# A change to a kernel

A Trainium2 kernel in Tile for eight cores. Each change is traced through the code before it is run; then its result is given, and at the end why.

## The inputs

From the reference program:

~~~python
kernel_name = 'mk_metaformer_d1_conv_nchw384_r2_755444'
~~~

The reference program's inputs, by name, type and shape, before any split over the cores:

~~~text
x: bfloat16 [16, 192, 32, 32]
L0_conv_weight: bfloat16 [192, 1, 7, 7]
L0_ffn_W1: bfloat16 [768, 192]
L0_ffn_b1: bfloat16 [768]
L0_ffn_W2: bfloat16 [192, 768]
L0_ffn_b2: bfloat16 [192]
~~~

## The kernel

This version passes the check below. Lines that stand in the diff are not repeated here, as marked.

~~~python
import numpy as np
from concourse import mybir, bass
from concourse.expressions import smax, smin
from concourse.libnrt import PhysicalAddress
from concourse.replica_groups import get_dma_mask_from_physical, logical_to_physical_core_id
bf = mybir.dt.bfloat16
f32 = mybir.dt.float32
AF = mybir.ActivationFunctionType
OP = mybir.AluOpType
AX = mybir.AxisListType
G8 = [list(range(8))]
# ... lines 12 to 18 stand in the diff
    return PhysicalAddress.from_phys(logical_to_physical_core_id(q, node), node_id=node)
def kernel(tc, ins, outs):
    nc = tc.nc
    x, out = ins["x"], outs[0]
    wc, W1, b1, W2, b2 = (ins[k] for k in ("L0_conv_weight", "L0_ffn_W1", "L0_ffn_b1", "L0_ffn_W2", "L0_ffn_b2"))
# ... lines 24 to 338 stand in the diff
~~~

## The check

Each version is built for the chip and then run in the instruction-level simulator with its race detector on. The run must end, and the outputs must be finite and agree with the reference within bounds. A version can fail by a data race, a semaphore race, a deadlock, NaN or inf, wrong values, a read of memory that it has not written, or a refusal by the build. The simulator fills memory that was never written with NaN and refuses most reads of bytes that still belong to an earlier tile. Tile gives a tile its slot at its first write; tiles of one tag take their slots in the order in which the code first writes them, while other ready work may be reordered; a deadlock over slots is found when the kernel is built. The race detector takes semaphore waits and drains, with what follows from them, as order. Queue order serves between TensorE's matmuls and transposes, except in the row-tile case below; on another engine it does not order a compute instruction's write after an earlier compute instruction's read, whatever the distance. It also counts as data races, when nothing orders them, two engines on one PSUM bank and 32-partition quadrant, reads included; two matmuls from different row tiles of one tiling mode into one bank and quadrant; and two Pool instructions in which different Q7 cores both read or both write the same 16 partitions, the cores being counted from each operand's start partition. A wait on an engine's compute instruction covers its earlier compute instructions. Most reads of SBUF or PSUM bytes last written under another tensor's name are refused, padding included.

## Change 1, to the kernel above

~~~diff
--- before.py
+++ after.py
@@ -12,7 +12,6 @@
 EPS = 1e-5
 QB = 128.0
 QC = float(np.float32(128.0 - 1e-5))
-NG = 5
 def input_shard_spec():
     return {}
 def _loc(q, node):
@@ -24,315 +23,409 @@
     h = np.arange(768)
     oh1 = np.zeros((128, 6, 5), np.float32)
     for g in range(5):
-        m = (h // 153 == g).astype(np.float32) / (153 * 192)
-        oh1[:, :, g] = m.reshape(6, 128).T
+        oh1[:, :, g] = (h // 153 == g).astype(np.float32).reshape(6, 128).T
     ohT1 = np.stack([(h // 153 == g).astype(np.float32) for g in range(5)])
     val1 = (h < 765).astype(np.float32).reshape(6, 128).T.copy()
-    c = np.arange(192)
-    rows2 = np.full((128, 2), -1)
-    rows2[64:128, 0] = np.arange(64)
-    rows2[:, 1] = 64 + np.arange(128)
-    oh2 = np.zeros((128, 2, 5), np.float32)
-    ohT2 = np.zeros((5, 2, 128), np.float32)
-    val2 = np.zeros((128, 2), np.float32)
-    for p in range(128):
-        for t in range(2):
-            r = rows2[p, t]
-            if 0 <= r < 190:
-                oh2[p, t, r // 38] = 1.0 / (38 * 768)
-                ohT2[r // 38, t, p] = 1.0
-                val2[p, t] = 1.0
-    ind10 = np.zeros((120, 10), np.float32)
-    for p in range(120):
-        ind10[p, p // 12] = 1.0
-    pk = np.zeros((128, 30 + 10 + 6 + 2 + 10), np.float32)
-    pk[:, 0:30] = oh1.reshape(128, 30)
-    pk[:, 30:40] = oh2.reshape(128, 10)
-    pk[:, 40:46] = val1
-    pk[:, 46:48] = val2
-    pk[:120, 48:58] = ind10
-    pkT = np.concatenate([ohT1, ohT2.reshape(5, 256)], axis=1)
+    r2 = np.arange(192)
+    oh2 = np.zeros((96, 2, 5), np.float32)
+    for g in range(5):
+        oh2[:, :, g] = (r2 // 38 == g).astype(np.float32).reshape(2, 96).T
+    ohT2 = np.stack([(r2 // 38 == g).astype(np.float32) for g in range(5)])
+    val2 = (r2 < 190).astype(np.float32).reshape(2, 96).T.copy()
+    ind = np.zeros((112, 14), np.float32)
+    for p in range(112):
+        ind[p, p // 8] = 1.0
+    NB = 128 + 30 + 10 + 14
+    pb = np.zeros((128, NB), np.float32)
+    pb[:, 0:128] = np.eye(128)
+    pb[:, 128:158] = oh1.reshape(128, 30)
+    pb[:96, 158:168] = oh2.reshape(96, 10)
+    pb[:112, 168:182] = ind
+    pk = np.zeros((128, NB + 8), np.float32)
+    pk[:, 0:NB] = pb
+    pk[:, NB : NB + 6] = val1
+    pk[:96, NB + 6 : NB + 8] = val2
+    pkT = np.concatenate([ohT1, ohT2], axis=1)
+    mk = np.zeros((8, 9), np.float32)
+    mk3 = np.zeros((8, 3, 32), np.float32)
+    for p in range(8):
+        hf = p // 4
+        mk[p, 4 * hf : 4 * hf + 4] = 1.0
+        mk[p, 8] = 1.0 - hf
+        mk3[p, 0, 4 * hf : 4 * hf + 4] = 1.0
+        mk3[p, 1, 16:24] = 1.0
+        mk3[p, 2, 24:28] = 1.0
     t_pk = nc.inline_tensor(pk, name="tpk")
     t_pkT = nc.inline_tensor(pkT, name="tpkT")
-    t_id = nc.inline_tensor(np.eye(128, dtype=np.float32), name="tid")
-    wq = nc.dram_tensor("wq_scratch", [192, 19, 8], bf, kind="Internal")
+    t_mk = nc.inline_tensor(mk, name="tmk")
+    t_mk3 = nc.inline_tensor(mk3, name="tmk3")
+    t_mk2 = nc.inline_tensor(mk3[0, 1:3, 16:32].copy(), name="tmk2")
+    wq = nc.dram_tensor("wq_scratch", [192, 27, 8], bf, kind="Internal")
     with (
         tc.sbuf_pool(name="sb", bufs=1) as P1,
         tc.sbuf_pool(name="wk", bufs=2) as P2,
         tc.psum_pool(name="psC", bufs=1) as PC,
-        tc.psum_pool(name="psT", bufs=1) as PT,
         tc.psum_pool(name="psS", bufs=1) as PS,
-        tc.psum_pool(name="ps1", bufs=2) as PY1,
-        tc.psum_pool(name="ps2", bufs=1) as PY2,
+        tc.psum_pool(name="psM", bufs=4) as PM,
     ):
-        pid_s = nc.sync.partition_id()
-        start_s = smin(smax(4 * pid_s - 3, 0), 22)
-        pid_g = nc.gpsimd.partition_id()
-        eoff = smin(4 * pid_g, 3) + smax(4 * pid_g - 25, 0)
-        xr = P1.tile([120, 16, 16, 32], bf, name="xr")
-        for q in range(4):
-            for rr in range(10):
-                src = x[4 * q : 4 * q + 4, :, bass.ds(start_s + (9 - rr), 1), :].rearrange("b (g c) r w -> c (b g r) w", c=12)
-                nc.sync.dma_start(out=xr[12 * rr : 12 * rr + 12, 4 * q : 4 * q + 4].rearrange("c b g w -> c (b g) w"), in_=src)
-        wt = P1.tile([96, 2, 7, 7], bf, name="wt")
-        nc.scalar.dma_start(out=wt[:].rearrange("p t i j -> p t (i j)"), in_=wc[:, :, :, :].rearrange("(t p) o i j -> p t (o i j)", t=2))
+        def mm():
+            return PM.tile([128, 512], f32, name="mm")
+        def small():
+            return PS.tile([128, 512], f32, name="sm")
+        def place(e):
+            pid = e.partition_id()
+            half = (pid // 4).with_bounds(min_val=0, max_val=1)
+            rb = (pid % 4).with_bounds(min_val=0, max_val=3)
+            start = smin(smax(8 * rb - 3, 0), 18).with_bounds(min_val=0, max_val=18)
+            eoff = (6 + start - 8 * rb).with_bounds(min_val=0, max_val=6)
+            return pid, half, start, eoff
+        pid_s, half_s, start_s, eoff_s = place(nc.sync)
+        pid_g, half_g, start_g, eoff_g = place(nc.gpsimd)
+        wt = P1.tile([96, 2, 49], bf, name="wt")
+        nc.scalar.dma_start(out=wt[:], in_=wc[:, :, :, :].rearrange("(t p) o i j -> p t (o i j)", t=2))
+        pkt = P1.tile([128, NB + 8], f32, name="pkt")
+        nc.scalar.dma_start(out=pkt[:], in_=t_pk[:, :])
+        stg = P2.tile([128, 6144], bf, name="y1")
+        w1 = stg[:, 0:1152].rearrange("p (t c) -> p t c", t=6)
+        w2 = stg[0:96, 1152:2688].rearrange("p (t c) -> p t c", t=2)
+        sg1 = stg[:, 2688:3840].rearrange("p (t c) -> p t c", t=6)
+        sg2 = stg[0:96, 3840:5376].rearrange("p (t c) -> p t c", t=2)
+        nc.scalar.dma_start(out=w1, in_=W1[:, :].rearrange("(t p) c -> p t c", p=128))
+        nc.scalar.dma_start(out=w2, in_=W2[:, :].rearrange("(t p) c -> p t c", p=96))
+        pktT = P1.tile([5, 960], f32, name="pktT")
+        nc.scalar.dma_start(out=pktT[:], in_=t_pkT[:, :])
+        base3 = [9 * half_s, 9 * half_s + 3]
+        base1 = [2 * half_s + 6, 8 * half_s + 7]
+        xr = []
+        def load_x(q):
+            t = P2.tile([126, 4, 24, 32], bf, name="xr")
+            xr.append(t)
+            for c in range(8):
+                for b0, nb, sl in ((base3[q], 3, 0), (base1[q], 1, 3)):
+                    src = x[bass.ds(b0, nb), :, bass.ds(start_s, 14), :].rearrange("b (g c) r w -> c r (b g) w", c=8)[c]
+                    nc.sync.dma_start(out=t[c:112:8, sl : sl + nb].rearrange("p b g w -> p (b g) w"), in_=src)
+        load_x(0)
+        wpad = P1.tile([96, 2, 27, 8], bf, name="wpad")
+        nc.vector.memset(wpad[:], 0.0)
+        nc.vector.memset(wpad[:, :, 13:14, 7:8], 1.0)
+        T = P1.tile([126, 24, 8, 64], bf, name="T")
+        nc.vector.memset(T[0:112, 0:14], 0.0)
+        nc.gpsimd.memset(T[0:112, 14:24], 0.0)
+        wt4 = wt[:].rearrange("p t (i j) -> p t i j", j=7)
         wa = P1.tile([96, 2, 7, 7], f32, name="wa")
         wb = P1.tile([96, 2, 7, 7], f32, name="wb")
-        wpad = P1.tile([96, 2, 19, 8], bf, name="wpad")
-        nc.vector.memset(wpad[:], 0.0)
-        nc.vector.memset(wpad[:, :, 9:10, 7:8], 1.0)
+        wc4 = P1.tile([96, 2, 7, 7], f32, name="wc4")
         for i in range(7):
-            nc.vector.tensor_tensor(wa[:, :, i, :], wt[:, :, i, :], wt[:, :, :, 6 - i], OP.add)
+            nc.vector.tensor_tensor(wa[:, :, i, :], wt4[:, :, i, :], wt4[:, :, :, 6 - i], OP.add)
         for i in range(7):
             nc.vector.tensor_copy(wb[:, :, i, :], wa[:, :, :, 6 - i])
-        wc4 = P1.tile([96, 2, 7, 7], f32, name="wc4")
         for i in range(7):
             nc.vector.tensor_tensor(wc4[:, :, i, :], wa[:, :, i, :], wb[:, :, :, 6 - i], OP.add)
-        nc.vector.tensor_scalar(wpad[:, :, 6:13, 0:7], wc4[:], 0.25, None, OP.mult)
-        nc.scalar.dma_start(out=wq[:, :, :].rearrange("(t p) e d -> p t (e d)", t=2), in_=wpad[:].rearrange("p t e d -> p t (e d)"))
-        T = P1.tile([120, 16, 12, 32], bf, name="T")
-        nc.gpsimd.memset(T[:], 0.0)
-        for cc_ in range(12):
-            src = wq[:, bass.ds(eoff, 13), :].rearrange("(g c) e d -> c g (e d)", c=12)[cc_]
-            base = bass.AP(tensor=src.tensor, offset=src.offset, ap=[[8, 10], [12 * 152, 16], [1, 32]])
-            nc.gpsimd.dma_start(out=T[cc_:120:12, :, cc_, :], in_=base)
-        pkt = P1.tile([128, 58], f32, name="pkt")
-        nc.scalar.dma_start(out=pkt[:], in_=t_pk[:, :])
-        pktT = P1.tile([5, 1024], f32, name="pktT")
-        nc.scalar.dma_start(out=pktT[:], in_=t_pkT[:, :])
-        idf = P1.tile([128, 128], f32, name="idf")
-        nc.scalar.dma_start(out=idf[:], in_=t_id[:, :])
-        idb = P1.tile([128, 128], bf, name="idb")
-        nc.vector.tensor_copy(idb[:], idf[:])
-        ind = P1.tile([120, 10], bf, name="ind")
-        nc.vector.tensor_copy(ind[:], pkt[0:120, 48:58])
-        nhalf = P1.tile([128, 10], f32, name="nhalf")
-        nc.gpsimd.memset(nhalf[:], -0.5)
-        ones1 = P1.tile([1, 128], f32, name="ones1")
-        nc.gpsimd.memset(ones1[:], 1.0)
-        w1 = P1.tile([128, 6, 192], bf, name="w1")
-        nc.scalar.dma_start(out=w1[:], in_=W1[:, :].rearrange("(t p) c -> p t c", p=128))
-        w2 = P1.tile([128, 2, 768], bf, name="w2")
-        nc.vector.memset(w2[0:64, 0, :], 0.0)
-        nc.scalar.dma_start(out=w2[64:128, 0, :], in_=W2[0:64, :])
-        nc.scalar.dma_start(out=w2[:, 1, :], in_=W2[64:192, :])
-        b1c = P1.tile([128, 6], f32, name="b1c")
-        b2c = P1.tile([128, 2], f32, name="b2c")
-        nc.vector.memset(b2c[:], 0.0)
-        with nc.allow_non_contiguous_dma(reason="bias columns"):
-            nc.gpsimd.dma_start(out=b1c[:], in_=b1[:].rearrange("(t p) -> p t", p=128))
-            nc.gpsimd.dma_start(out=b2c[64:128, 0:1], in_=b2[0:64].rearrange("(p o) -> p o", o=1))
-            nc.gpsimd.dma_start(out=b2c[:, 1:2], in_=b2[64:192].rearrange("(p o) -> p o", o=1))
-        rs1 = P1.tile([128, 6], f32, name="rs1")
-        nc.vector.tensor_reduce(rs1[:], w1[:], AX.X, OP.add)
-        rs2 = P1.tile([128, 2], f32, name="rs2")
-        nc.vector.tensor_reduce(rs2[:], w2[:], AX.X, OP.add)
-        pm = PS.tile([128, 512], f32, name="sm")
-        for t in range(6):
-            nc.tensor.matmul(pm[0:5, 0:1], lhsT=pkt[:, 5 * t : 5 * t + 5], rhs=rs1[:, t : t + 1], start=(t == 0), stop=(t == 5))
-        gm = P1.tile([5, 2], f32, name="gm")
-        nc.vector.tensor_copy(gm[:, 0:1], pm[0:5, 0:1])
-        for t in range(2):
-            nc.tensor.matmul(pm[0:5, 1:2], lhsT=pkt[:, 30 + 5 * t : 35 + 5 * t], rhs=rs2[:, t : t + 1], start=(t == 0), stop=(t == 1))
-        nc.vector.tensor_copy(gm[:, 1:2], pm[0:5, 1:2])
-        nm = P1.tile([128, 8], f32, name="nm")
-        pm2 = PS.tile([128, 512], f32, name="sm")
-        for t in range(6):
-            nc.tensor.matmul(pm2[:, t : t + 1], lhsT=pktT[:, 128 * t : 128 * t + 128], rhs=gm[:, 0:1], start=True, stop=True)
-        for t in range(2):
-            nc.tensor.matmul(pm2[:, 6 + t : 7 + t], lhsT=pktT[:, 768 + 128 * t : 896 + 128 * t], rhs=gm[:, 1:2], start=True, stop=True)
-        nc.vector.tensor_scalar(nm[:], pm2[:, 0:8], -1.0, None, OP.mult)
-        sg1 = P1.tile([128, 6, 192], bf, name="sg1")
-        for t in range(6):
-            nc.scalar.activation(sg1[:, t, :], w1[:, t, :], AF.Sign, bias=nm[:, t : t + 1], scale=pkt[:, 40 + t : 41 + t])
-        sg2 = P1.tile([128, 2, 768], bf, name="sg2")
-        for t in range(2):
-            nc.scalar.activation(sg2[:, t, :], w2[:, t, :], AF.Sign, bias=nm[:, 6 + t : 7 + t], scale=pkt[:, 46 + t : 47 + t])
-        W1A = P1.tile([128, 768], bf, name="W1A")
-        W1B = P1.tile([128, 768], bf, name="W1B")
-        nc.vector.memset(W1B[64:128, :], 0.0)
-        W2T = P1.tile([128, 6, 2, 128], bf, name="W2T")
-        for part in range(2):
-            for half in range(2):
-                pt = PT.tile([128, 4, 128], bf, name="pt")
-                for j in range(3):
-                    t = half * 3 + j
-                    if part == 0:
-                        nc.tensor.transpose(pt[:, j, :], sg1[:, t, 0:128], idb[:])
-                    else:
-                        nc.tensor.transpose(pt[0:64, j, :], sg1[:, t, 128:192], idb[:])
-                n = 128 if part == 0 else 64
-                dst = W1A if part == 0 else W1B
-                nc.vector.tensor_copy(dst[0:n, half * 384 : half * 384 + 384], pt[0:n, 0:3, :].rearrange("p j f -> p (j f)"))
-        for hh in range(2):
-            for half in range(2):
-                pt = PT.tile([128, 4, 128], bf, name="pt")
-                for j in range(3):
-                    k = half * 3 + j
-                    nc.tensor.transpose(pt[:, j, :], sg2[:, hh, 128 * k : 128 * k + 128], idb[:])
-                nc.vector.tensor_copy(W2T[:, half * 3 : half * 3 + 3, hh, :], pt[:, 0:3, :])
-        xh = P1.tile([120, 4, 16, 38, 4], bf, name="xh")
-        for q in range(4):
-            nc.gpsimd.memset(xh[:, q, :, 0:3, :], 0.0)
-            nc.gpsimd.memset(xh[:, q, :, 35:38, :], 0.0)
-        xA = P1.tile([128, 16, 128], bf, name="xA")
-        tX = P1.tile([128, 2, 16, 128], bf, name="tX")
-        Gt = [P1.tile([128, 2, 3 if g < NG else 1, 8, 128], bf, name=f"G{g}") for g in range(NG + 1)]
-        lg = [P1.tile([1, 1], f32, name=f"lg{k}") for k in range(2 * NG)]
-        gam = [P1.tile([1, 8], f32, name=f"gam{k}") for k in range(2 * NG)]
-        with tc.collective(replica_groups=G8, shared_outs=[t[:] for t in gam + Gt], sems=3 * NG + 1) as cc:
+        nc.vector.tensor_scalar(wpad[:, :, 10:17, 0:7], wc4[:], 0.25, None, OP.mult)
+        nc.sync.dma_start(out=wq[:, :, :].rearrange("(t p) e d -> p t (e d)", t=2), in_=wpad[:].rearrange("p t e d -> p t (e d)"))
+        for c in range(8):
+            e, eo = (nc.sync, eoff_s) if c % 2 else (nc.gpsimd, eoff_g)
+            s_ = wq[:, bass.ds(eo, 21), :].rearrange("(g c) e d -> c g (e d)", c=8)[c]
+            e.dma_start(out=T[c:112:8, :, c, :], in_=bass.AP(tensor=s_.tensor, offset=s_.offset, ap=[[8, 14], [8 * 216, 24], [1, 64]]))
+        s_ = wq[:, bass.ds(eoff_s, 21), :]
+        nc.sync.dma_start(out=T[112:126].rearrange("p g c f -> p (g c) f"), in_=bass.AP(tensor=s_.tensor, offset=s_.offset, ap=[[8, 14], [216, 192], [1, 64]]))
+        load_x(1)
+        cb = P1.tile([128, NB], bf, name="cb")
+        nc.vector.tensor_copy(cb[:], pkt[:, 0:NB])
+        idb = cb[:, 0:128]
+        idf = pkt[:, 0:128]
+        indb = cb[0:112, 168:182]
+        ones3 = P1.tile([3, 128], f32, name="ones3")
+        nc.gpsimd.memset(ones3[:], 1.0)
+        mkt = P1.tile([128, 9], f32, name="mkt")
+        nc.gpsimd.dma_start(out=mkt[:], in_=t_mk[bass.ds(pid_g, 1), :].partition_broadcast(128))
+        mk3t = P1.tile([3, 32], f32, name="mk3t")
+        nc.gpsimd.dma_start(out=mk3t[:], in_=t_mk3[bass.ds(pid_g, 1), :, :].rearrange("o p f -> p (o f)"))
+        mk2t = P1.tile([2, 16], f32, name="mk2t")
+        nc.gpsimd.dma_start(out=mk2t[:], in_=t_mk2[:, :])
+        W1A = P1.tile([96, 768], bf, name="W1A")
+        W1B = P1.tile([97, 768], bf, name="W1B")
+        W2T = P1.tile([128, 6, 2, 96], bf, name="W2T")
+        b2b = P1.tile([96, 2], bf, name="b2b")
+        with nc.allow_non_contiguous_dma(reason="bias column"):
+            nc.gpsimd.dma_start(out=W1B[96:97, :], in_=b1[:].rearrange("(o f) -> o f", o=1))
+            nc.gpsimd.dma_start(out=b2b[:], in_=b2[:].rearrange("(t p) -> p t", p=96))
+        b2c = P1.tile([96, 2], f32, name="b2c")
+        nc.vector.tensor_copy(b2c[:], b2b[:])
+        xA = P1.tile([96, 8, 256], bf, name="xA")
+        xB = P1.tile([97, 8, 256], bf, name="xB")
+        nc.gpsimd.memset(xB[96:97], 1.0)
+        xw, xh = [], []
+        for q in range(2):
+            t = P2.tile([126, 24, 32, 4], bf, name="xw")
+            nc.gpsimd.memset(t[96:126], 1.0)
+            xw.append(t)
+            t = P2.tile([126, 24, 38, 4], bf, name="xh")
+            nc.gpsimd.memset(t[:, :, 0:3, :], 0.0)
+            nc.gpsimd.memset(t[:, :, 35:38, :], 0.0)
+            xh.append(t)
+        NI = [3, 3, 2]
+        Gt = [P1.tile([96, 8, 2, n, 256], bf, name=f"G{i}") for i, n in enumerate(NI)]
+        NX = [1, 3, 1, 1, 2]
+        lg = [P1.tile([n, 1], f32, name=f"lg{k}") for k, n in enumerate(NX)]
+        gam = [P1.tile([n, 8], f32, name=f"gam{k}") for k, n in enumerate(NX)]
+        with tc.collective(replica_groups=G8, shared_outs=[t[:] for t in gam + Gt], sems=8) as cc:
             sems = cc.sems
-            def send_out(g):
-                n_img = 3 if g < NG else 1
+            def send_out(s):
+                G = Gt[s]
+                src = G[:, 0].rearrange("p h i f -> p (h i f)")
                 for arm in tc.SwitchCoreId([mybir.EngineType.Pool], n=128):
                     rank = arm.logical % 8
                     base = arm.logical - rank
                     tgt = _loc(base, arm.node_id_4)
                     if rank != 0:
                         mask = get_dma_mask_from_physical(arm.pa.phys, tgt.phys)
-                        for b in range(n_img):
-                            cc.remote_dma(Gt[g][:, 1, b, rank], Gt[g][:, 1, b, 0], remote_sem=sems[2 * NG + g], pid=tgt.pnc, routing_id=tgt.rid, dma_engine_mask=mask)
-                            cc.remote_dma(Gt[g][64:128, 0, b, rank], Gt[g][64:128, 0, b, 0], remote_sem=sems[2 * NG + g], pid=tgt.pnc, routing_id=tgt.rid, dma_engine_mask=mask)
+                        dst = G[:, rank].rearrange("p h i f -> p (h i f)")
+                        cc.remote_dma(dst, src, remote_sem=sems[5 + s], pid=tgt.pnc, routing_id=tgt.rid, dma_engine_mask=mask)
                     else:
                         n = 0
                         for r in range(1, 8):
                             sp = _loc(base + r, arm.node_id_4)
-                            n += 2 * n_img * bin(get_dma_mask_from_physical(sp.phys, arm.pa.phys)).count("1")
-                        cc.wait_inc(sems[2 * NG + g], n, acquire=[Gt[g][:]])
-                b0 = 3 * g
+                            n += bin(get_dma_mask_from_physical(sp.phys, arm.pa.phys)).count("1")
+                        cc.wait_inc(sems[5 + s], n, acquire=[G[:]])
                 with tc.If(pid_s == 0):
-                    nc.sync.dma_start(out=out[b0 : b0 + n_img, 64:192].rearrange("b c r w -> c b (r w)"), in_=Gt[g][:, 1].rearrange("p b r f -> p b (r f)"))
-                    nc.sync.dma_start(out=out[b0 : b0 + n_img, 0:64].rearrange("b c r w -> c b (r w)"), in_=Gt[g][64:128, 0].rearrange("p b r f -> p b (r f)"))
-            def exchange(k, src):
-                pmx = P2.tile([128, 1], f32, name="pmx")
-                nc.vector.tensor_reduce(pmx[:], src, AX.X, OP.max, apply_absolute_value=True)
-                tp = PS.tile([128, 512], f32, name="sm")
-                nc.tensor.transpose(tp[0:1, 0:128], pmx[:], idf[:])
-                nc.vector.tensor_reduce(lg[k][:], tp[0:1, 0:128], AX.X, OP.max)
-                inc = cc.remote_dma_broadcast_einops(gam[k][:], lg[k][:], remote_sem=sems[k], repeat="R p c -> S p (R c)")
+                    for hf in range(2):
+                        if s < 2:
+                            b0 = 9 * hf + 3 * s
+                            o = out[b0 : b0 + 3]
+                        else:
+                            o = out[6:8] if hf == 0 else out[8:16:7]
+                        for i in range(NI[s]):
+                            for hh in range(2):
+                                nc.sync.dma_start(out=o[i, 96 * hh : 96 * hh + 96].rearrange("c (b r) w -> c b (r w)", b=4), in_=G[:, 4 * hf : 4 * hf + 4, hh, i, :])
+            def exch_send(k, pmx, P):
+                n = NX[k]
+                tp = small()
+                nc.tensor.transpose(tp[0:n, 0:P], pmx, idf[0:P, 0:P])
+                nc.vector.tensor_reduce(lg[k][:], tp[0:n, 0:P], AX.X, OP.max)
+                return cc.remote_dma_broadcast_einops(gam[k][:], lg[k][:], remote_sem=sems[k], repeat="R p c -> S p (R c)")
+            def exch_recv(k, inc, name):
+                n = NX[k]
                 cc.wait_inc(sems[k], inc, acquire=[gam[k][:]])
-                bp = PS.tile([128, 512], f32, name="sm")
-                nc.tensor.matmul(bp[:, 0:8], lhsT=ones1[:], rhs=gam[k][:], start=True, stop=True)
-                gx = P2.tile([128, 1], f32, name="gx")
-                nc.vector.tensor_reduce(gx[:], bp[:, 0:8], AX.X, OP.max)
-                gy = P2.tile([128, 1], f32, name="gy")
-                nc.vector.tensor_scalar(gy[:], gx[:], EPS, 1.0 / QB, OP.add, OP.mult)
-                s = P2.tile([128, 1], f32, name="sc")
-                nc.vector.reciprocal(s[:], gy[:])
-                return s
+                gm = P2.tile([3, 4, 8], f32, name="gm")
+                bp = small()
+                if n == 1:
+                    nc.vector.tensor_tensor(gm[0:1, 0], gam[k][:], mkt[0:1, 0:8], OP.mult)
+                    nb, no = 8, 1
+                elif n == 3:
+                    nc.vector.tensor_tensor(gm[:], gam[k][:].unsqueeze(1).to_broadcast([3, 4, 8]), mk3t[:].rearrange("p (a b) -> p a b", b=8), OP.mult)
+                    nb, no = 32, 2
+                else:
+                    nc.vector.tensor_tensor(gm[0:2, 0:2], gam[k][:].unsqueeze(1).to_broadcast([2, 2, 8]), mk2t[:].rearrange("p (a b) -> p a b", b=8), OP.mult)
+                    nb, no = 16, 1
+                nc.tensor.matmul(bp[:, 0:nb], lhsT=ones3[0:n, :], rhs=gm[0:n, 0 : nb // 8].rearrange("p a b -> p (a b)"), start=True, stop=True)
+                gx = P2.tile([128, 2], f32, name="gx")
+                nc.vector.tensor_reduce(gx[:, 0:no], bp[:, 0:nb].rearrange("p (o f) -> p o f", o=no), AX.X, OP.max)
+                ga = P2.tile([128, 2], f32, name="ga")
+                nc.vector.tensor_scalar(ga[:, 0:no], gx[:, 0:no], EPS, 1.0 / QB, OP.add, OP.mult)
+                gb = P2.tile([128, 2], f32, name="gb")
+                nc.vector.scalar_tensor_tensor(gb[:, 0:no], gx[:, 0:no], 1.0 / QC, ga[:, 0:no], OP.mult, OP.max)
+                sc = P1.tile([128, 2], f32, name="sc" + name)
+                nc.vector.reciprocal(sc[:, 0:no], gb[:, 0:no])
+                return sc
             def front(q):
-                i0 = 4 * q
-                xq = xr[:, i0 : i0 + 4]
-                xw = P2.tile([120, 16, 32, 4], bf, name="xw")
-                nc.scalar.copy(xw[:].rearrange("p g w b -> p b g w"), xq)
-                xwf = xw[:].rearrange("p g w b -> p g (w b)")
-                xsq = P2.tile([120, 16, 128], bf, name="xsq")
-                nc.vector.tensor_tensor(xsq[:], xwf, xwf, OP.mult)
-                ps = PS.tile([128, 512], f32, name="sm")
-                for g in range(16):
-                    nc.tensor.matmul(ps[:, 0:10], lhsT=xwf[:, g, :], rhs=ind[:], start=(g == 0), stop=(g == 15))
-                for g in range(16):
-                    nc.tensor.matmul(ps[:, 10:20], lhsT=xsq[:, g, :], rhs=ind[:], start=(g == 0), stop=(g == 15))
-                m = P2.tile([128, 10], f32, name="m")
-                nc.vector.tensor_scalar(m[:], ps[:, 0:10], 1.0 / 192, None, OP.mult)
-                m2 = P2.tile([128, 10], f32, name="m2")
+                xsq = P1.tile([126, 24, 32, 4], bf, name="xsq")
+                nc.scalar.activation(xsq[0:112].rearrange("p g w b -> p b g w"), xr[q][0:112], AF.Square)
+                nc.vector.tensor_copy(xw[q][0:112].rearrange("p g w b -> p b g w"), xr[q][0:112])
+                xwf = xw[q][:].rearrange("p g w b -> p g (w b)")
+                xsf = xsq[:].rearrange("p g w b -> p g (w b)")
+                ps = small()
+                for g in range(24):
+                    nc.tensor.matmul(ps[:, 16:30], lhsT=xsf[0:112, g, :], rhs=indb, start=(g == 0), stop=(g == 23))
+                for g in range(24):
+                    nc.tensor.matmul(ps[:, 0:14], lhsT=xwf[0:112, g, :], rhs=indb, start=(g == 0), stop=(g == 23))
+                m = P2.tile([128, 14], f32, name="m")
+                nc.vector.tensor_scalar(m[:], ps[:, 0:14], 1.0 / 192, None, OP.mult)
+                m2 = P2.tile([128, 14], f32, name="m2")
                 nc.vector.tensor_tensor(m2[:], m[:], m[:], OP.mult)
-                v = P2.tile([128, 10], f32, name="v")
-                nc.vector.scalar_tensor_tensor(v[:], ps[:, 10:20], 1.0 / 192, m2[:], OP.mult, OP.subtract)
-                v2 = P2.tile([128, 10], f32, name="v2")
+                v = P2.tile([128, 14], f32, name="v")
+                nc.vector.scalar_tensor_tensor(v[:], ps[:, 16:30], 1.0 / 192, m2[:], OP.mult, OP.subtract)
+                v2 = P2.tile([128, 14], f32, name="v2")
                 nc.vector.tensor_scalar(v2[:], v[:], 0.0, 1e-6, OP.max, OP.add)
-                r = P2.tile([128, 10], f32, name="r")
-                nc.gpsimd.tensor_tensor(r[:], v2[:], nhalf[:], OP.pow)
-                rb = P2.tile([128, 2, 10, 12], bf, name="rb")
-                nc.vector.tensor_copy(rb[:, 0], r[:].unsqueeze(2).to_broadcast([128, 10, 12]))
-                nc.vector.tensor_tensor(rb[:, 1], m[:].unsqueeze(2).to_broadcast([128, 10, 12]), r[:].unsqueeze(2).to_broadcast([128, 10, 12]), OP.mult)
-                pr = PS.tile([128, 512], f32, name="sm")
-                for k in range(2):
-                    nc.tensor.matmul(pr[0:120, 128 * k : 128 * k + 128], lhsT=rb[:, k].rearrange("p a b -> p (a b)"), rhs=idb[:], start=True, stop=True)
-                RM = P2.tile([120, 2, 128], bf, name="RM")
-                nc.scalar.copy(RM[:].rearrange("p k f -> p (k f)"), pr[0:120, 0:256])
-                t1 = P2.tile([120, 16, 128], bf, name="xsq")
-                nc.vector.tensor_tensor(t1[:], xwf, RM[:, 0:1].to_broadcast([120, 16, 128]), OP.mult)
-                xhf = xh[:, q].rearrange("p g w b -> p g (w b)")
-                nc.vector.tensor_tensor(xhf[:, :, 12:140], t1[:], RM[:, 1:2].to_broadcast([120, 16, 128]), OP.subtract)
-                pc = PC.tile([128, 2, 512], f32, name="pc")
-                for g in range(16):
-                    o = pc[:, g // 8, (g % 8) * 48 : (g % 8) * 48 + 48]
+                sd = P2.tile([128, 14], f32, name="sd")
+                nc.scalar.activation(sd[:], v2[:], AF.Sqrt)
+                r = P2.tile([128, 14], f32, name="r")
+                nc.vector.reciprocal(r[:], sd[:])
+                rb = P2.tile([128, 126], bf, name="rb")
+                nc.vector.tensor_copy(rb[:, 0:112].rearrange("p (a b) -> p a b", b=8), r[:].unsqueeze(2).to_broadcast([128, 14, 8]))
+                nc.vector.scalar_tensor_tensor(rb[:, 112:126], m[:], -1.0, r[:], OP.mult, OP.mult)
+                pr = small()
+                nc.tensor.matmul(pr[0:126, 0:128], lhsT=rb[:], rhs=idb, start=True, stop=True)
+                RM = P2.tile([126, 1, 128], bf, name="RM")
+                nc.scalar.copy(RM[:, 0], pr[0:126, 0:128])
+                xhf = xh[q][:].rearrange("p g w b -> p g (w b)")
+                nc.vector.tensor_tensor(xhf[:, :, 12:140], xwf, RM[:].to_broadcast([126, 24, 128]), OP.mult)
+            tts = []
+            def conv(q):
+                xwf = xw[q][:].rearrange("p g w b -> p g (w b)")
+                xhf = xh[q][:].rearrange("p g w b -> p g (w b)")
+                pc = PC.tile([128, 3, 512], f32, name="pc")
+                for g in range(24):
+                    o = pc[:, g // 8, (g % 8) * 64 : (g % 8) * 64 + 64]
                     Tg = T[:, g].rearrange("p c (o d) -> p c o d", d=8)
                     for d in range(8):
                         if d < 7:
-                            l = xhf[:, g, 4 * (6 - d) : 4 * (6 - d) + 128]
+                            l, rr = xhf[:, g, 4 * d : 4 * d + 128], Tg[:, :, :, d]
                         else:
-                            l = xwf[:, g, :]
-                        nc.tensor.matmul(o, lhsT=l, rhs=Tg[:, :, :, d], start=(d == 0), stop=(d == 7))
-                pv = pc[:, :, 0:384].rearrange("p b (k r) -> p b k r", r=4)
-                st = P2.tile([128, 4, 6], f32, name="st")
-                mv = P2.tile([128, 4, 2], f32, name="mv")
-                for rw in range(4):
+                            l, rr = xwf[0:112, g, :], Tg[0:112, :, :, d]
+                        nc.tensor.matmul(o, lhsT=l, rhs=rr, start=(d == 0), stop=(d == 7))
+                pv = pc[:].rearrange("p b (k r) -> p b k r", r=8)
+                tt = P2.tile([128, 8, 192], bf, name="tt")
+                tts.append(tt)
+                nc.scalar.copy(tt[:].rearrange("p r (b k) -> p r b k", b=3), pv.rearrange("p b k r -> p r b k"))
+                st = P2.tile([128, 8, 6], f32, name="st")
+                mv = P2.tile([128, 8, 2], f32, name="mv")
+                for rw in range(8):
                     nc.vector.bn_stats(st[:, rw, :], pv[:, :, :, rw])
-                for rw in range(4):
+                for rw in range(8):
                     nc.vector.bn_aggr(mv[:, rw, :], st[:, rw, :])
-                ve = P2.tile([128, 4], f32, name="ve")
+                ve = P2.tile([128, 8], f32, name="ve")
                 nc.vector.tensor_scalar(ve[:], mv[:, :, 1], 1e-5, None, OP.add)
-                rs = P2.tile([128, 4], f32, name="rs")
-                nc.gpsimd.tensor_tensor(rs[:], ve[:], nhalf[:, 0:4], OP.pow)
-                nmr = P2.tile([128, 4], f32, name="nmr")
-                nc.vector.scalar_tensor_tensor(nmr[:], mv[:, :, 0], -1.0, rs[:], OP.mult, OP.mult)
-                tt = P2.tile([128, 4, 2, 2, 96], bf, name="tt")
-                nc.vector.tensor_copy(tt[:, :, 1], pv.rearrange("p b k r -> p r b k"))
-                for rw in range(4):
-                    nc.scalar.activation(tt[:, rw, 0], pv[:, :, :, rw], AF.Identity, bias=nmr[:, rw : rw + 1], scale=rs[:, rw : rw + 1])
-                tf = tt[:].rearrange("p r s b k -> p r (s b k)")
-                for blk in range(3):
-                    pt = PT.tile([128, 4, 128], bf, name="pt")
-                    for rw in range(4):
-                        nc.tensor.transpose(pt[:, rw, :], tf[:, rw, 128 * blk : 128 * blk + 128], idb[:])
-                    dst = xA if blk == 0 else tX[:, blk - 1]
-                    o = dst[:, i0 : i0 + 4, :].rearrange("p b (r w) -> p r b w", r=4)
-                    i_ = pt[:].rearrange("p r (w b) -> p r b w", b=4)
-                    if blk == 0:
-                        nc.scalar.copy(o, i_)
-                    else:
-                        nc.vector.tensor_copy(o, i_)
-            def ffn1(g):
-                y1 = P2.tile([128, 6, 384], bf, name="y1")
-                ra = xA[:, 3 * g : 3 * g + 3, :].rearrange("p b f -> p (b f)")
-                rb_ = tX[:, 0, 3 * g : 3 * g + 3, :].rearrange("p b f -> p (b f)")
+                sd = P2.tile([128, 8], f32, name="sd2")
+                nc.scalar.activation(sd[:], ve[:], AF.Sqrt)
+                return tt, mv, sd
+            def ln2(q, tt, mv, sd):
+                rs = P2.tile([128, 8], f32, name="rs")
+                nc.vector.reciprocal(rs[:], sd[:])
+                t0 = P2.tile([128, 8, 192], bf, name="t0")
+                nc.vector.tensor_tensor(t0[:], tt[:], mv[:, :, 0:1].to_broadcast([128, 8, 192]), OP.subtract)
+                dg = P2.tile([128, 8, 128], bf, name="dg")
+                nc.vector.tensor_tensor(dg[:], idb.unsqueeze(1).to_broadcast([128, 8, 128]), rs[:].unsqueeze(2).to_broadcast([128, 8, 128]), OP.mult)
+                for hh in range(2):
+                    dst = (xA if hh == 0 else xB)[0:96, 4 * q : 4 * q + 4].rearrange("p b (r w) -> p r b w", r=8)
+                    for rh in range(2):
+                        pt = mm()
+                        for j in range(4):
+                            r_ = 4 * rh + j
+                            nc.tensor.matmul(pt[0:96, 128 * j : 128 * j + 128], lhsT=t0[:, 7 - r_, 96 * hh : 96 * hh + 96], rhs=dg[:, 7 - r_].rearrange("p (w b) -> p b w", b=4), start=True, stop=True)
+                        i_ = pt[0:96].rearrange("p (r b w) -> p r b w", r=4, b=4)
+                        if rh == 0:
+                            nc.scalar.copy(dst[:, 4 * rh : 4 * rh + 4], i_)
+                        else:
+                            nc.vector.tensor_copy(dst[:, 4 * rh : 4 * rh + 4], i_)
+            y1s = []
+            mxs = P1.tile([128, 2, 4], f32, name="mxs")
+            mxp = P1.tile([128, 2, 2, 4], f32, name="mxp")
+            def ffn1(q):
+                y1 = P2.tile([128, 6144], bf, name="y1")
+                y1v = y1[:].rearrange("p (t f) -> p t f", t=6)
+                y1s.append(y1v)
+                for bk in range(2):
+                    ra = xA[:, 4 * q + 2 * bk : 4 * q + 2 * bk + 2, :].rearrange("p b f -> p (b f)")
+                    rb_ = xB[:, 4 * q + 2 * bk : 4 * q + 2 * bk + 2, :].rearrange("p b f -> p (b f)")
+                    for t in range(6):
+                        py = mm()
+                        nc.tensor.matmul(py[:], lhsT=W1A[:, 128 * t : 128 * t + 128], rhs=ra, start=True, stop=False)
+                        nc.tensor.matmul(py[:], lhsT=W1B[:, 128 * t : 128 * t + 128], rhs=rb_, start=False, stop=True)
+                        nc.scalar.copy(y1v[:, t, 512 * bk : 512 * bk + 512], py[:])
+                for bk in range(2):
+                    for th in range(2):
+                        nc.vector.tensor_reduce(mxp[:, q, th, 2 * bk : 2 * bk + 2], y1v[:, 3 * th : 3 * th + 3, 512 * bk : 512 * bk + 512].rearrange("p t (b f) -> p b t f", b=2), AX.XY, OP.max, apply_absolute_value=True)
+                nc.vector.tensor_tensor(mxs[:, q], mxp[:, q, 0], mxp[:, q, 1], OP.max)
+            SETS = [[(0, 0, 2, 0), (0, 2, 1, 2)], [(1, 0, 2, 0), (1, 2, 1, 2)], [(0, 3, 1, 0), (1, 3, 1, 1)]]
+            def ffn2(s, sc):
+                G = Gt[s]
+                for q, b0, nb, gi in SETS[s]:
+                    f0, n = 256 * b0, 256 * nb
+                    hv = y1s[q][:, :, f0 : f0 + n]
+                    nc.scalar.activation(hv, hv, AF.Gelu, scale=sc)
+                    for hh in range(2):
+                        p2 = mm()
+                        for k in range(6):
+                            nc.tensor.matmul(p2[0:96, 0:n], lhsT=W2T[:, k, hh, :], rhs=y1s[q][:, k, f0 : f0 + n], start=(k == 0), stop=(k == 5))
+                        nc.scalar.activation(G[:, 0, hh, gi : gi + nb, :], p2[0:96, 0:n].rearrange("p (b f) -> p b f", b=nb), AF.Identity, bias=b2c[:, hh : hh + 1])
+                ni = NI[s]
+                pmx = P2.tile([128, 3], f32, name="pmx")
+                if s < 2:
+                    nc.vector.tensor_reduce(pmx[0:96, 0:1], G[:, 0], AX.XYZ, OP.max, apply_absolute_value=True)
+                    return exch_send(2 + s, pmx[0:96, 0:1], 96)
+                nc.vector.tensor_reduce(pmx[0:96, 0:2], G[:, 0].rearrange("p h i f -> p i h f"), AX.XY, OP.max, apply_absolute_value=True)
+                return exch_send(4, pmx[0:96, 0:2], 96)
+            idp = idb.rearrange("p (w b) -> p b w", b=4)
+            def final(s, sc):
+                G = Gt[s]
+                for q, b0, nb, gi in SETS[s]:
+                    for hh in range(2):
+                        tf = mm()
+                        tfv = tf[0:96, 0 : 256 * nb].rearrange("p (b r w) -> p r b w", b=nb, r=8)
+                        for r_ in range(8):
+                            nc.tensor.matmul(tfv[:, r_], lhsT=tts[q][:, 7 - r_, 96 * hh : 96 * hh + 96], rhs=idp[:, b0 : b0 + nb], start=True, stop=True)
+                        g_ = G[:, 0, hh, gi : gi + nb, :]
+                        nc.vector.scalar_tensor_tensor(g_, g_, sc if q == 0 or s < 2 else sc2z[0:96, 0:1], tf[0:96, 0 : 256 * nb].rearrange("p (b f) -> p b f", b=nb), OP.mult, OP.add)
+                send_out(s)
+            def weights():
+                pm = small()
                 for t in range(6):
-                    py = PY1.tile([128, 512], f32, name="py")
-                    nc.tensor.matmul(py[:, 0:384], lhsT=W1A[:, 128 * t : 128 * t + 128], rhs=ra, start=True, stop=False)
-                    nc.tensor.matmul(py[:, 0:384], lhsT=W1B[:, 128 * t : 128 * t + 128], rhs=rb_, start=False, stop=True)
-                    nc.scalar.activation(y1[:, t, :], py[:, 0:384], AF.Identity, bias=b1c[:, t : t + 1])
-                s1 = exchange(g, y1[:].rearrange("p t f -> p (t f)"))
-                return y1, s1
-            def ffn2(g, y1, s1):
-                hb = P2.tile([128, 6, 384], bf, name="hb")
-                nc.scalar.activation(hb[:], y1[:], AF.Gelu, scale=s1[:])
-                nc.vector.tensor_scalar(hb[:], hb[:], QC, None, OP.min)
-                p2 = PY2.tile([128, 2, 512], f32, name="p2")
+                    nc.tensor.matmul(pm[0:5, 0:192], lhsT=cb[:, 128 + 5 * t : 133 + 5 * t], rhs=w1[:, t, :], start=(t == 0), stop=(t == 5))
+                gs = P1.tile([5, 4], f32, name="gs")
+                nc.vector.tensor_reduce(gs[:, 0:1], pm[0:5, 0:192], AX.X, OP.add)
+                pm = small()
+                for j in range(4):
+                    t, f = j // 2, j % 2
+                    nc.tensor.matmul(pm[0:5, 0:384], lhsT=cb[0:96, 158 + 5 * t : 163 + 5 * t], rhs=w2[:, t, 384 * f : 384 * f + 384], start=(j == 0), stop=(j == 3))
+                nc.vector.tensor_reduce(gs[:, 1:2], pm[0:5, 0:384], AX.X, OP.add)
+                nc.vector.tensor_scalar(gs[:, 2:3], gs[:, 0:1], -1.0 / (153 * 192), None, OP.mult)
+                nc.vector.tensor_scalar(gs[:, 3:4], gs[:, 1:2], -1.0 / (38 * 768), None, OP.mult)
+                pm = small()
+                for t in range(6):
+                    nc.tensor.matmul(pm[:, t : t + 1], lhsT=pktT[:, 128 * t : 128 * t + 128], rhs=gs[:, 2:3], start=True, stop=True)
+                for t in range(2):
+                    nc.tensor.matmul(pm[0:96, 6 + t : 7 + t], lhsT=pktT[:, 768 + 96 * t : 864 + 96 * t], rhs=gs[:, 3:4], start=True, stop=True)
+                nm = P1.tile([128, 8], f32, name="nm")
+                nc.vector.tensor_copy(nm[:, 0:6], pm[:, 0:6])
+                nc.vector.tensor_copy(nm[0:96, 6:8], pm[0:96, 6:8])
+                for t in range(6):
+                    nc.scalar.activation(sg1[:, t, :], w1[:, t, :], AF.Sign, bias=nm[:, t : t + 1], scale=pkt[:, NB + t : NB + t + 1])
+                for t in range(2):
+                    nc.scalar.activation(sg2[:, t, :], w2[:, t, :], AF.Sign, bias=nm[0:96, 6 + t : 7 + t], scale=pkt[0:96, NB + 6 + t : NB + 7 + t])
+                for part in range(2):
+                    pt = mm()
+                    pt2 = mm()
+                    for t in range(6):
+                        o = pt if t < 3 else pt2
+                        nc.tensor.matmul(o[0:96, 128 * (t % 3) : 128 * (t % 3) + 128], lhsT=sg1[:, t, 96 * part : 96 * part + 96], rhs=idb, start=True, stop=True)
+                    dst = W1A if part == 0 else W1B
+                    nc.vector.tensor_copy(dst[0:96, 0:384], pt[0:96, 0:384])
+                    nc.vector.tensor_copy(dst[0:96, 384:768], pt2[0:96, 0:384])
                 for hh in range(2):
+                    pt = mm()
+                    pt2 = mm()
                     for k in range(6):
-                        nc.tensor.matmul(p2[:, hh, 0:384], lhsT=W2T[:, k, hh, :], rhs=hb[:, k, :], start=(k == 0), stop=(k == 5))
-                y2 = P2.tile([128, 2, 384], bf, name="y2")
-                for hh in range(2):
-                    nc.scalar.activation(y2[:, hh, :], p2[:, hh, 0:384], AF.Identity, bias=b2c[:, hh : hh + 1])
-                s2 = exchange(NG + g, y2[:].rearrange("p t f -> p (t f)"))
-                return y2, s2
-            def final(g, y2, s2):
-                vq = P2.tile([128, 2, 384], bf, name="vq")
-                nc.vector.tensor_scalar(vq[:], y2[:], s2[:], QC, OP.mult, OP.min)
-                for hh in range(2):
-                    nc.vector.scalar_tensor_tensor(
-                        Gt[g][:, hh, :, 0, :], vq[:, hh].rearrange("p (b f) -> p b f", b=3), -QC, tX[:, hh, 3 * g : 3 * g + 3, :], OP.max, OP.add)
-                send_out(g)
-            ready = {0: 0, 1: 1, 2: 2, 3: 2, 4: 3}
-            for q in range(4):
-                front(q)
-                if q == 3:
-                    for hh in range(2):
-                        nc.vector.tensor_copy(Gt[NG][:, hh, 0, 0, :], tX[:, hh, 15, :])
-                    send_out(NG)
-                for g in [g for g in range(NG) if ready[g] == q]:
-                    a = ffn1(g)
-                    b = ffn2(g, *a)
-                    final(g, *b)
+                        o = pt if k < 3 else pt2
+                        nc.tensor.matmul(o[:, 96 * (k % 3) : 96 * (k % 3) + 96], lhsT=sg2[:, hh, 128 * k : 128 * k + 128], rhs=cb[0:96, 0:96], start=True, stop=True)
+                    nc.vector.tensor_copy(W2T[:, 0:3, hh, :], pt[:, 0:288].rearrange("p (k f) -> p k f", k=3))
+                    nc.vector.tensor_copy(W2T[:, 3:6, hh, :], pt2[:, 0:288].rearrange("p (k f) -> p k f", k=3))
+            weights()
+            front(0)
+            front(1)
+            c0 = conv(0)
+            ln2(0, *c0)
+            c1 = conv(1)
+            ffn1(0)
+            pm0 = P2.tile([128, 3], f32, name="pmx")
+            nc.vector.tensor_reduce(pm0[:, 0:1], mxs[:, 0, 0:3], AX.X, OP.max)
+            i0 = exch_send(0, pm0[:, 0:1], 128)
+            ln2(1, *c1)
+            ffn1(1)
+            pm1 = P2.tile([128, 3], f32, name="pmx")
+            nc.vector.tensor_reduce(pm1[:, 0:1], mxs[:, 1, 0:3], AX.X, OP.max)
+            nc.vector.tensor_copy(pm1[:, 1:3], mxs[:, :, 3])
+            i1 = exch_send(1, pm1[:], 128)
+            sA = exch_recv(0, i0, "A")
+            j0 = ffn2(0, sA[:, 0:1])
+            sB = exch_recv(1, i1, "B")
+            j1 = ffn2(1, sB[:, 0:1])
+            sC = exch_recv(2, j0, "C")
+            final(0, sC[0:96, 0:1])
+            j2 = ffn2(2, sB[:, 1:2])
+            sD = exch_recv(3, j1, "D")
+            final(1, sD[0:96, 0:1])
+            sE = exch_recv(4, j2, "E")
+            sc2z = P1.tile([128, 1], f32, name="sc2z")
+            nc.vector.tensor_tensor(sc2z[:], sE[:, 0:1], mkt[:, 8:9], OP.mult)
+            final(2, sE[0:96, 0:1])
~~~

### Trace

1. The hunks in order.
 - Constants: `NG` goes. `oh1` loses its scaling, the row tables become 96-row, and `mk`, `mk3`, `mk2` appear.
 - Pools: PC, PS and `PM` (bufs=4) replace five PSUM pools.
 - Loads: `xr` becomes [126,4,24,32] per q with rows in order, `wq` gets 27 rows, and T becomes [126,24,8,64].
 - Tag `y1` also holds the weight staging.
 - Pool memsets: `T[0:112, 14:24]`, `ones3`, `xB[96:97]`, `t[96:126]` of xw, and the two pads of xh.
 - Collective: sems 16 to 8, `lg`/`gam` get 1, 3, 1, 1 and 2 rows, and each rank but 0 sends one remote DMA per set.
 - Compute: front, conv, ln2, ffn1, ffn2, final and weights are all rewritten.

2. PSUM space. `pc` has 3 banks, `sm` has 1 and `mm` has 4. That is 8 of 8, so it fits. Tag `sm` goes through weights (3), front (2 each), two sends and then alternating receives and sends, with two receives at the end. Each tile's last reader precedes the next first write in code order, so no cycle over slots appears.

3. SBUF space in bytes per partition. In P1, T is 24576, Gt is 8192*(3+3+2) = 65536, xsq 6144, xA and xB 8192, W1A, W1B and W2T 5376, pktT 3840, and the rest about 4400, for about 118000. In P2, y1 12288, xr and xw 12288, xh 7296, tt and t0 6144, dg 2048 and about 1400 of small tiles, doubled, give about 83000. About 201000 against about 208 KiB leaves about 11 KiB.

4. Image and row indices. Half 0 loads images 0-2 with 6 and 3-5 with 7; half 1 loads 9-11 with 8 and 12-14 with 15. rb 0, 1, 2, 3 give start 0, 5, 13, 18 and eoff 6, 3, 3, 0, so `ds(eo, 21)` ends at 27 at most. The hand pattern reaches 13*8+64 = 168 = 21*8.

5. Is the convolution still right with unreversed rows? T at row p, output o, holds e = eo+p+o, and kernel row i = e-10. With p = in-start and eo = 6+start-8rb, in = (8rb+7-o)+i-3. Output o is therefore row 7-o, which `tts[q][:, 7 - r_]` and `t0[:, 7 - r_]` undo. Columns use `4 * d`, giving in = w+d-3, the same sense. The residual tap is e=13, the centre of 10..16, at d=7 with raw xw.

6. Who writes partitions 112-125? xw gets 1.0 from `nc.gpsimd.memset(t[96:126], 1.0)`, and the later copy replaces 96-111. RM holds -m*r there, through `rb[:, 112:126]`. T[112:126] is filled by its own DMA for every (g c). xh has both pads from memsets and 12:140 from the product. The d=7 matmul and the statistics stop at 112, so the unwritten xsq and xr rows are never read.

7. Tag `y1` has three tiles on two slots: stg, y1(0), y1(1). The third waits for the last reader of stg, in `weights()`, which depends on nothing later. Each y1 is wholly written before it is read.

8. Accumulation. In `ps`, columns 16:30 accumulate over 24 matmuls, then 0:14. The second `start` clears bits of a finished group, since TensorE pairs on one bank keep queue order. `pt` groups are single matmuls. All operands start at partition 0, so no second row tile arises.

9. Exchange. For k=1, row 0 goes to columns 0-7 for the own half, row 1 to 16-23 and row 2 to 24-27. The maximum over two sixteens yields set 1's scale and the scale for {6,7,8}. For k=4 the two groups fold into one. sc2z is zero on half 1, so image 15 keeps only its residual. Folding the clip into gb holds scaled values within QC, up to rounding.

10. Waits. Semaphores 0-4 serve exchanges and 5-7 the sends. The count n adds one popcount per sending rank, matching one remote DMA each. On rank 0, `send_out(0)` waits only for the other ranks' final(0), which needs exchange 2 and nothing after it. No cycle is seen.

11. New Pool instructions. The earlier Pool compute all started at partition 0. Now `nc.gpsimd.memset(t[96:126], 1.0)` starts at 96. Cores counted from the operand's start give core 0 to 96-111 and core 1 to 112-125. The next Pool memset, `nc.gpsimd.memset(t[:, :, 0:3, :], 0.0)`, starts at 0 with 126 partitions, so core 6 writes 96-111 and core 7 writes 112-125. Different cores write the same two blocks of 16 partitions.

12. Does anything order that pair? The Trainium skill's GPSIMD page says consecutive Pool instructions are no barrier between Q7 cores and that a semaphore wait is needed where one reads partitions that a different core wrote in the preceding one. The two memsets write different tiles, xw and xh, so no data dependency asks Tile for a wait. The DMAs into T wait on the T memset, which covers only what precedes it. The DMAs for mkt, mk3t, mk2t, W1B and b2b read no Pool result. Between xw[0] and xh[0], then xh[0] and xw[1], then xw[1] and xh[1], no line waits on Pool.

13. Would sharing bytes be required for a report? The tiles are disjoint in bytes. The check, however, names the same 16 partitions and includes two reads, which could not conflict over bytes. Taken literally, the pair counts. `nc.gpsimd.memset(xB[96:97], 1.0)` adds another start-96 write against the same xh memsets.

14. Could another schedule remove it? There are two start-96 memsets of xw and four start-0 memsets of xh, all free of inputs. Separating them needs a Pool wait on Pool's own work between each kind, and only the T DMAs bring one. Reordering therefore does not clear every pair.

15. Operand legality at the remaining places. `scalar_tensor_tensor` in final and front has one PSUM input. Pool touches no PSUM. The 30-partition access from 96 stays inside the last quadrant. DVE pairs of SBUF inputs start at 0.

16. Weighing: values, slots, space, waits and indices close. The one finding is the unordered Pool pair from starts 96 and 0, met early during set-up on any schedule. What remains uncertain is whether the detector compares partitions alone, or whether the builder adds an ordering not printed. The forecast is a data race.

Verdict before the run: it fails with a data race (chance of passing: 42 in 100).

### Result

The version passed the check.

## Why change 1 passed

A near version was refused by the build:

~~~text
AssertionError: expected contiguous dims after the partition dim: ap=[[12288, 96], [1024, 6], [1, 256]]
~~~

From that version to this one (the hunks that bear on the fault; 6 others are left out):

~~~diff
--- before.py
+++ after.py
@@ -166,5 +166,5 @@
             xh.append(t)
         NI = [3, 3, 2]
-        Gt = [P1.tile([96, 2, 2, n, 4, 256], bf, name=f"G{i}") for i, n in enumerate(NI)]
+        Gt = [P1.tile([96, 8, 2, n, 256], bf, name=f"G{i}") for i, n in enumerate(NI)]
         NX = [1, 3, 1, 1, 2]
         lg = [P1.tile([n, 1], f32, name=f"lg{k}") for k, n in enumerate(NX)]
@@ -174,5 +174,5 @@
             def send_out(s):
                 G = Gt[s]
-                src = G[:, 0, :, :, 0, :].rearrange("p h i f -> p (h i) f")
+                src = G[:, 0].rearrange("p h i f -> p (h i f)")
                 for arm in tc.SwitchCoreId([mybir.EngineType.Pool], n=128):
                     rank = arm.logical % 8
@@ -181,5 +181,5 @@
                     if rank != 0:
                         mask = get_dma_mask_from_physical(arm.pa.phys, tgt.phys)
-                        dst = G[:, rank // 4, :, :, rank % 4, :].rearrange("p h i f -> p (h i) f")
+                        dst = G[:, rank].rearrange("p h i f -> p (h i f)")
                         cc.remote_dma(dst, src, remote_sem=sems[5 + s], pid=tgt.pnc, routing_id=tgt.rid, dma_engine_mask=mask)
                     else:
~~~

What the near version had wrong was the operand of `cc.remote_dma`. The near version declared `[96, 2, 2, n, 4, 256]`, with the rank index split into the half and a dimension of 4 just before the 256 elements. Fixing that 4 in `G[:, 0, :, :, 0, :]` leaves, for n = 3, six runs of 256 elements, 4*256 = 1024 apart, in a row of 2*2*3*4*256 = 12288. That is the printed `[[12288, 96], [1024, 6], [1, 256]]`, and `p (h i) f` cannot close the gaps. `dst` had the same strides, so the message does not say which operand was refused; either way it is set 0 or 1, where n is 3, since set 2 would give a row of 8192 and four runs.

The deciding rule, contiguous dims after the partition dim, comes from the message. The passing `Gt` is `[96, 8, 2, n, 256]`, with the rank outermost after the partitions. `G[:, 0].rearrange("p h i f -> p (h i f)")` and `G[:, rank]` are each one run of 2*n*256 elements: 1536 for sets 0 and 1, 1024 for set 2. Each set is therefore one legal remote DMA per sender, and `n` adds one mask popcount per sender.

The pass does not settle the chip.

The trace in hindsight. Steps 12, 14 and 16 went wrong. Step 11's core arithmetic for `nc.gpsimd.memset(t[96:126], 1.0)` against `nc.gpsimd.memset(t[:, :, 0:3, :], 0.0)` is right, and the hazard is real on trn2. What was assumed is that nothing orders the pair "on any schedule". Step 12 read waits off code order and data dependencies, though the check lets ready work be reordered and Tile generates the semaphores. Step 16 admitted an ordering not printed, yet forecast the race. The run reported none; which order or wait protected these memsets is not printed.

Step 10 counted increments for `cc.remote_dma(dst, src, ...)` but no step tested the shape of those operands, where the near version broke. The declaration of `Gt` and the two rearranges showed the contiguous runs. Step 10 also lets rank 0's `send_out(0)` wait; `cc.wait_inc` only declares the count, and later accesses of `G` wait, such as the output DMAs.

To carry over. When a buffer pushed by `cc.remote_dma` is reshaped, work out each operand's strides after the partition dim and check that they form one contiguous run. Do not call two Pool instructions unordered on every schedule when the waits Tile emits are not printed.
